# A change to a kernel

A Trainium2 kernel in Tile for eight cores. Each change is traced through the code before it is run; then its result is given, and at the end why.

## The inputs

From the reference program:

~~~python
kernel_name = 'mk_sandwich_d1_jaxref_r4_fad10a'
~~~

The reference program's inputs, by name, type and shape, before any split over the cores:

~~~text
L0_attn_x: bfloat16 [4, 1024, 256]
L0_attn_Wc_down: bfloat16 [256, 128]
L0_attn_Wq_up: bfloat16 [128, 256]
L0_attn_Wkv_up: bfloat16 [128, 32]
L0_attn_Wc_proj: bfloat16 [256, 256]
L0_ffn_centroids: bfloat16 [8, 256]
L0_ffn_ln_g: bfloat16 [8, 256]
L0_ffn_ln_b: bfloat16 [8, 256]
L0_ffn_W1: bfloat16 [8, 256, 1024]
L0_ffn_b1: bfloat16 [8, 1024]
L0_ffn_W2: bfloat16 [8, 1024, 256]
L0_ffn_b2: bfloat16 [8, 256]
~~~

## The kernel

This version passes the check below. Parts that the changes do not touch are left out, as marked.

~~~python
import contextlib
import ml_dtypes
import numpy as np
from concourse import mybir
import concourse.bass as bass
from concourse.libnrt import ArmIdentity
from concourse.kernels.custom_comms.operand import get_peer_info
dt = mybir.dt
AF = mybir.ActivationFunctionType
ALU = mybir.AluOpType
ET = mybir.EngineType
AX = mybir.AxisListType
F32, F16, BF = dt.float32, dt.float16, dt.bfloat16
EPS = 1e-5
GROUPS = [[0, 1], [2, 3]]
CAP = 64
NOV = 3
RANGE2 = 256.0
HIGH = 100000
AHEAD = 2
def input_shard_spec():
    return {"L0_attn_x": (("core_a", "core_b"), None, None)}
def _tables():
    p = np.arange(128)
    ident = np.eye(128)
    upper = (p[:, None] < p[None, :]).astype(np.float64)
    ones = np.ones((128, 128))
    iota = np.tile(np.arange(896)[None], (128, 1))
    blocks = np.zeros((128, 512))
    for e in range(8):
        blocks[e, 64 * e:64 * e + 64] = 1
    cols = np.stack([p + 128 * s for s in range(5)] + [0 * p, 640 + (p % 64), 0 * p, 0 * p, 0 * p], 1)
    const_d = np.tile((512 - 64 - 64 * np.arange(8))[None], (128, 1))
    t16 = np.concatenate([ident, upper, ones, iota, blocks, cols, const_d, p[:, None]], 1).astype(np.float16)
    offs = {}
    o = 0
    for n, w in (("ident", 128), ("upper", 128), ("ones", 128), ("iota", 896), ("blocks", 512), ("cols", 10), ("const_d", 8), ("pcol", 1)):
        offs[n] = (o, w)
        o += w
    tok = np.array([2 * (i % 64) + i // 64 for i in range(128)])
    mask = np.stack([(tok[:, None] <= 2 * np.arange(64)[None] + a) for a in range(2)]).astype(np.float16) * np.float16(65504)
    col = np.arange(-768, 1024)
    tok2 = 128 * (col // 128) + tok[col % 128]
    mask2 = np.stack([np.where(tok2[None] <= 2 * p[:, None] + a, 0.0, -1e30) for a in range(2)]).astype(ml_dtypes.bfloat16)
    return t16, offs, mask, mask2
def kernel(tc, ins, outs):
    nc = tc.nc
    out = outs[0]
    x = ins["L0_attn_x"]
    t16, offs, mask_np, mask2_np = _tables()
    d_t16 = nc.inline_tensor(t16, name="k_t16")
    d_mask = nc.inline_tensor(mask_np, name="k_mask")
    d_mask2 = nc.inline_tensor(mask2_np, name="k_mask2")
    with contextlib.ExitStack() as es:
        cst = es.enter_context(tc.tile_pool(name="cst", bufs=1))
        wk = es.enter_context(tc.tile_pool(name="wk", bufs=2))
        pp = es.enter_context(tc.tile_pool(name="pp", bufs=13))
        ps_s = es.enter_context(tc.tile_pool(name="ps_s", bufs=2, space=bass.MemoryType.PSUM))
        ps_v = es.enter_context(tc.tile_pool(name="ps_v", bufs=1, space=bass.MemoryType.PSUM))
        ps_w = es.enter_context(tc.tile_pool(name="ps_w", bufs=2, space=bass.MemoryType.PSUM))
        pro_es = contextlib.ExitStack()
        pro = pro_es.enter_context(tc.tile_pool(name="pro", bufs=1))
        def psum_v(dtype=F32):
            return ps_v.tile([128, 1024 if dtype == F32 else 2048], dtype, name="v", tag="v")
        PVs = [None, None]
        def psum_s():
            return ps_s.tile([128, 2, 512], F32, name="s", tag="s")
        def psum_w(dtype=F32):
            return ps_w.tile([128, 512 if dtype == F32 else 1024], dtype, name="w", tag="w")
        xt = pro.tile([128, 4, 2, 256], BF, name="xt")
        def load_x(j, eng):
            eng.dma_start(out=xt[:, j], in_=x[0, 256 * j:256 * j + 256, :].rearrange("(p s) d -> p s d", s=2))
        T16 = cst.tile([128, t16.shape[1]], F16, name="T16")
        wc = cst.tile([128, 2, 128], BF, name="wc")
        wq = cst.tile([128, 256], BF, name="wq")
        wkv = cst.tile([128, 32], BF, name="wkv")
# ... lines 77 to 87 left out
        mask = cst.tile([128, 64], F16, name="mask")
        xo = cst.tile([128, 4, 256], BF, name="xo")
        mask2 = pro.tile([128, 1792], BF, name="mask2")
        wp = cst.tile([128, 2, 256], BF, name="wp")
        cen = cst.tile([8, 256], BF, name="cen")
        lng = cst.tile([128, 256], BF, name="lng")
        lnb = cst.tile([128, 256], BF, name="lnb")
        b2 = cst.tile([128, 256], BF, name="b2")
        b1 = cst.tile([128, 1024], BF, name="b1")
        W1 = cst.tile([128, 8, 2, 1024], BF, name="W1")
        W2 = cst.tile([128, 8, 8, 256], BF, name="W2")
        mhalf = cst.tile([128, 8], F32, name="mhalf")
        nc.gpsimd.memset(mhalf[:], -0.5)
        wqp = cst.tile([128, 16, 32], BF, name="wqp")
        wkp = cst.tile([128, 4, 32], BF, name="wkp")
        v_sb = cst.tile([128, 8, 32], F16, name="v_sb")
        def zero(t):
            nc.gpsimd.memset(t.bitcast(dt.uint32), 0)
        zero(wkp[:].rearrange("p r c -> p (r c)"))
# ... lines 107 to 118 left out
        for dst, key in ((lng, "ln_g"), (lnb, "ln_b"), (b2, "b2"), (b1, "b1")):
# ... lines 120 to 122 left out
        for e in range(0, 8, 2):
            nc.sync.dma_start(out=W2[:, e:e + 2], in_=ins["L0_ffn_W2"][e:e + 2].rearrange("e (k p) d -> p e k d", p=128))
        def tab(n, rows=128):
            o, w = offs[n]
            return T16[0:rows, o:o + w]
        ident, upper, ones = tab("ident"), tab("upper"), tab("ones")
        xn = pro.tile([128, 4, 2, 256], F16, name="xn")
        xnT = pro.tile([128, 2, 4, 256], F16, name="xnT")
        latT = pro.tile([128, 4, 256], F16, name="latT")
        kT = cst.tile([128, 1024], F16, name="kT")
        qT = cst.tile([128, 4, 512], F16, name="qT")
        sqk = pro.tile([32, 1024], BF, name="sqk")
        sqq = pro.tile([128, 4, 512], BF, name="sqq")
        mv1 = cst.tile([128, 4, 2, 2], F32, name="mv1")
        rs1 = cst.tile([128, 4, 2], F32, name="rs1")
        latv = latT[:].rearrange("l j t -> l (j t)").rearrange("l (b c) -> l b c", c=128)
        def rsqrt(dst, src, on_act):
            if on_act:
                nc.scalar.activation(dst, src, AF.Ln)
                nc.scalar.activation(dst, dst, AF.Exp, scale=-0.5)
            else:
                n = src.shape[-1]
                nc.gpsimd.tensor_tensor(out=dst, in0=src, in1=mhalf[:, 0:n], op=ALU.pow)
        def copy(dst, src, on_act):
            if on_act:
                nc.scalar.copy(out=dst, in_=src)
            else:
                nc.vector.tensor_copy(out=dst, in_=src)
        def pro_stats(j, on_act):
            st = wk.tile([128, 2, 6], F32, name="st")
            for s in range(2):
                nc.vector.bn_stats(out=st[:, s], in_=xt[:, j, s])
            for s in range(2):
                nc.vector.bn_aggr(out=mv1[:, j, s], in_=st[:, s])
            nc.vector.tensor_scalar(rs1[:, j], mv1[:, j, :, 1], EPS, None, op0=ALU.add)
            rsqrt(rs1[:, j], rs1[:, j], on_act)
        def pro_norm(j):
            for s in range(2):
                nc.vector.tensor_scalar(xn[:, j, s], xt[:, j, s], mv1[:, j, s, 0:1], rs1[:, j, s:s + 1], op0=ALU.subtract, op1=ALU.mult)
        def pro_xT(j, act):
            pT = psum_w(F16)
            for k in range(2):
                for s in range(2):
                    nc.tensor.transpose(pT[:, (2 * k + s) * 128:(2 * k + s) * 128 + 128], xn[:, j, s, 128 * k:128 * k + 128], ident)
            for k in range(2):
                src = pT[:, 256 * k:256 * k + 256].rearrange("p (s h c) -> p h s c", s=2, h=2)
                dst = xnT[:, k, j].rearrange("p (h s c) -> p h s c", h=2, s=2)
                copy(dst, src, act and k == 0)
        def pro_lat(j, act):
            pl = psum_w()
            for k in range(2):
                nc.tensor.matmul(pl[:, 0:256], wc[:, k], xnT[:, k, j], start=(k == 0), stop=(k == 1))
            copy(latT[:, j], pl[:, 0:256], act)
        def pro_kv(j, act):
            pk = psum_w()
            nc.tensor.matmul(pk[:, 0:256], wkp[:].rearrange("p r c -> p (r c)"), latT[:, j], start=True, stop=True)
            for h in range(2):
                nc.tensor.matmul(pk[:, 256 + 16 * h:272 + 16 * h], latT[:, j, 128 * h:128 * h + 128], wkv[:, 16:32], start=True, stop=True)
            nc.vector.tensor_scalar(kT[:, 256 * j:256 * j + 256], pk[:, 0:256], kbias[:], None, op0=ALU.add)
            copy(v_sb[:, 2 * j:2 * j + 2, 1:17], pk[:, 256:288].rearrange("p (h c) -> p h c", h=2), act)
        def pro_q(jj, hg, act):
            pq = psum_w()
            for i in range(2):
                g = 2 * hg + i
                nc.tensor.matmul(pq[:, 256 * i:256 * i + 256], wqp[:, 4 * g:4 * g + 4].rearrange("p h c -> p (h c)"),
                                 latv[:, 4 * jj:4 * jj + 4, bass.ds(par * 64, 64)], start=True, stop=True)
            copy(qT[:, 2 * hg:2 * hg + 2, 256 * jj:256 * jj + 256], pq[:, 0:512].rearrange("p (g c) -> p g c", g=2), act)
        def squares_k():
            nc.vector.tensor_tensor(out=sqk[:], in0=kT[0:32], in1=kT[0:32], op=ALU.mult)
        def squares_q(jj):
            nc.vector.tensor_tensor(out=sqq[:, :, 256 * jj:256 * jj + 256], in0=qT[:, :, 256 * jj:256 * jj + 256], in1=qT[:, :, 256 * jj:256 * jj + 256], op=ALU.mult)
        def chunks(grp):
            q0, w = 128 * grp[0], 128 * len(grp)
            for kb in range(2 * grp[-1] + 2):
                c0 = max(q0, 64 * kb)
                n = q0 + w - c0
                gpc = 2 if n > 128 else 4
                for g0 in range(0, 4, gpc):
                    for rp in range(2):
                        yield kb, c0, n, gpc, g0, rp
        def score_exp(P, ch):
            kb, c0, n, gpc, g0, rp = ch
            sc = psum_s()
            for gi in range(gpc):
                for ri in range(2):
                    r = 2 * rp + ri
                    nc.tensor.matmul(sc[:, ri, gi * n:(gi + 1) * n], kT[32 * r:32 * r + 32, 128 * kb:128 * kb + 128],
                                     qT[32 * r:32 * r + 32, g0 + gi, c0:c0 + n], start=True, stop=True)
            nc.scalar.activation(P[:, :, 0:gpc * n], sc[:, :, 0:gpc * n], AF.Exp, scale=0.25)
        def newP():
            return pp.tile([128, 2, 512], F16, name="P", tag="P")
        def diag_mask(P, ch):
            kb, c0, n, gpc, g0, rp = ch
            if c0 == 64 * kb:
                pview = P[:, :, 0:gpc * n].rearrange("p r (g c) -> p r g c", g=gpc)
                nc.vector.tensor_tensor(out=pview[:, :, :, 0:64], in0=pview[:, :, :, 0:64],
                                        in1=mask[:].unsqueeze(1).unsqueeze(1).to_broadcast([128, 2, gpc, 64]), op=ALU.min)
        def add_values(pair, grp):
# ... lines 221 to 225 left out
            PV = PVs[gi_]
# ... lines 227 to 233 left out
        cT = cst.tile([128, 2, 8], BF, name="cT")
        gT = cst.tile([128, 2, 8], F32, name="gT")
        bT = cst.tile([128, 2, 8], F32, name="bT")
        def small_tables():
            pc = psum_w(BF)
            for k in range(2):
                for i, src in enumerate((cen, lng, lnb)):
                    nc.tensor.transpose(pc[:, 16 * i + 8 * k:16 * i + 8 * k + 8], src[0:8, 128 * k:128 * k + 128], identb[:])
            for i, dst in enumerate((cT, gT, bT)):
                nc.vector.tensor_copy(out=dst[:], in_=pc[:, 16 * i:16 * i + 16].rearrange("p (k e) -> p k e", k=2))
        def pairs(grp):
            chs = list(chunks(grp))
            return [(chs[i], chs[i + 1]) for i in range(0, len(chs), 2)]
# ... lines 247 to 250 left out
        kbias = cst.tile([128, 1], F32, name="kbias")
        nc.vector.tensor_reduce(out=kbias[:], in_=ident.rearrange("p (r c) -> p r c", r=4)[:, :, 16:17].rearrange("p r c -> p (r c)"), axis=AX.X, op=ALU.add)
        sel32 = cst.tile([128, 1], F32, name="sel32")
        nc.vector.tensor_reduce(out=sel32[:], in_=ident.rearrange("p (r c) -> p r c", r=4)[:, :, 0:16], axis=AX.XY, op=ALU.add)
        sel = cst.tile([128, 1], BF, name="sel")
        nc.vector.tensor_copy(out=sel[:], in_=sel32[:])
        ident32 = cst.tile([128, 128], F32, name="ident32")
        nc.gpsimd.tensor_copy(out=ident32[:], in_=ident)
        identb = cst.tile([8, 8], BF, name="identb")
# ... lines 260 to 279 left out
        A, B = GROUPS
        pairsA, pairsB = pairs(A), pairs(B)
        def scored(pair):
            res = []
            for ch in pair:
                P = newP()
                score_exp(P, ch)
                diag_mask(P, ch)
                res.append((P, ch))
            return tuple(res)
        def attend(todo, grp):
            prev = None
            for pair in todo:
                cur = scored(pair)
                if prev:
                    add_values(prev, grp)
                prev = cur
            return prev
        with tc.manual_schedule(engines={ET.PE}), tc.high_priority(offset=HIGH):
# ... lines 299 to 302 left out
        with tc.manual_schedule(engines={ET.PE}), tc.high_priority(offset=HIGH):
# ... lines 304 to 312 left out
        nm = wk.tile([128, 2], F32, name="nm")
# ... lines 314 to 318 left out
        nmr = wk.tile([1, 2], F32, name="nmr")
        nc.vector.tensor_reduce(out=nmr[:], in_=pnt[0:1, 0:256].rearrange("p (a b) -> p a b", a=2), axis=AX.X, op=ALU.max)
        safe = cst.tile([1, 1], dt.int32, name="safe")
        nc.vector.tensor_scalar(safe[:], nmr[:, 0:1], nmr[:, 1:2], RANGE2, op0=ALU.mult, op1=ALU.is_le)
        ok = nc.values_load(safe[0:1, 0:1], engines=[ET.PE, ET.Activation, ET.DVE, ET.Pool, ET.SP], min_val=0, max_val=1)
        with tc.If(ok == 0):
            nc.sync.dma_start(out=mask2[:], in_=d_mask2[bass.ds(par, 1)].rearrange("o p c -> (o p) c"))
            with tc.For_i(0, 4) as j:
                mrow = wk.tile([128, 4, 128], F16, name="mrow", bufs=1)
                nc.vector.memset(mrow[:], 0.0)
                mq = wk.tile([128, 4, 128], F16, name="mq", bufs=1)
                nc.vector.tensor_copy(out=mq[:], in_=qT[:, :, bass.ds(j * 128, 128)])
                mm = wk.tile([128, 1024], BF, name="mm", bufs=1)
# ... lines 332 to 341 left out
                for g in range(4):
                    nc.tensor.transpose(pm[:, 128 * g:128 * g + 128], mrow[:, g], ident)
                nc.vector.tensor_tensor(out=mq[:], in0=pm[:, 0:512].rearrange("p (g c) -> p g c", g=4), in1=mq[:], op=ALU.add)
                nc.vector.tensor_copy(out=qT[:, :, bass.ds(j * 128, 128)], in_=mq[:])
            add_values(attend(pairsA, A), A)
            for pair in ahead:
# ... lines 348 to 351 left out
        late = es.enter_context(tc.tile_pool(name="late", bufs=1))
# ... lines 353 to 356 left out
        W1x = late.tile([128, NOV, 2, 1024], BF, name="W1x")
        W2x = late.tile([128, NOV, 8, 256], BF, name="W2x")
        c32 = cst.tile([128, 10], F32, name="c32")
        tail = [False]
        flip = [0]
        wn = [0]
        spare = []
        def evac(dst, src, relu=False):
            flip[0] ^= 1
            if tail[0] and flip[0]:
                if relu:
                    nc.scalar.activation(dst, src, AF.Relu)
                else:
                    nc.scalar.copy(out=dst, in_=src)
            elif relu:
                nc.vector.tensor_scalar(dst, src, 0.0, None, op0=ALU.max)
            else:
                nc.vector.tensor_copy(out=dst, in_=src)
        def work():
            wn[0] += 1
            if tail[0] and wn[0] % 3:
                if not spare:
                    sc = psum_s()
                    spare.extend([sc[:, 0], sc[:, 1]])
                return spare.pop(0)
            return psum_w()
        nsl = 512 + CAP * NOV
        ne = CAP * NOV
        V = [{}, {}]
        def front(gi_, grp):
            nt = len(grp)
            PV = PVs[gi_]
            small = psum_v if tail[0] else psum_w
            G = f"g{gi_}"
            t_sb = cst.tile([128, nt, 256], F32, name="t_" + G)
            xln = cst.tile([128, nt, 256], F16, name="xln_" + G)
            xn4 = cst.tile([128, nt, 256], F16, name="xn4_" + G)
            OH = cst.tile([128, nt, 8], F16, name="OH_" + G)
            cc = cst.tile([128, nt], F32, name="cc_" + G)
            idx = cst.tile([128, nt], F32, name="idx_" + G)
            yu = wk.tile([128, 4, 256], F16, name="yu", bufs=1)
            for hb in range(2):
                if tail[0] and hb == 0:
                    nc.scalar.mul(out=yu[:, 0:2], in_=PV[:, 0:2], mul=1.0 / 256)
                else:
                    nc.vector.tensor_scalar(yu[:, 2 * hb:2 * hb + 2], PV[:, 2 * hb:2 * hb + 2], 1.0 / 256, None, op0=ALU.mult)
            yield
            pu = small(F16)
            for t in range(nt):
# ... lines 406 to 408 left out
            rden = wk.tile([128, nt, 16], F32, name="rden", bufs=1)
            nc.vector.reciprocal(rden[:], puv[:, :, :, 0])
            y = wk.tile([128, nt, 16, 16], F16, name="y", bufs=1)
# ... lines 412 to 419 left out
            yT = wk.tile([128, 2 * nt, 128], F16, name="yT", bufs=1)
# ... lines 421 to 423 left out
            st2 = wk.tile([128, nt, 6], F32, name="st2")
            mv2 = wk.tile([128, nt, 2], F32, name="mv2")
            rs2 = wk.tile([128, nt], F32, name="rs2")
# ... lines 427 to 436 left out
            st3 = wk.tile([128, nt, 6], F32, name="st3")
            mv3 = wk.tile([128, nt, 2], F32, name="mv3")
            ve3 = wk.tile([128, 2, nt], F32, name="ve3")
            rs3 = wk.tile([128, 2, nt], F32, name="rs3")
# ... lines 441 to 460 left out
            xT = wk.tile([128, 4, 128], F16, name="xT", bufs=1)
# ... lines 462 to 467 left out
            lg = wk.tile([128, nt, 8], F32, name="lg")
            nc.vector.tensor_copy(out=lg[:], in_=plg[:, 0:8 * nt].rearrange("p (t e) -> p t e", e=8))
            ix = wk.tile([128, nt, 8], dt.uint32, name="ix")
            mx = wk.tile([128, nt, 8], F32, name="mx")
# ... lines 472 to 477 left out
                nc.vector.tensor_scalar(OH[:, t], tab("iota")[:, 0:8], idx[:, t:t + 1], None, op0=ALU.is_equal)
# ... lines 479 to 487 left out
            slot = cst.tile([128, nt], F32, name="slot_" + G)
            rk = wk.tile([128, 2, nt], F32, name="rk")
            tmp = wk.tile([128, nt, 8], F32, name="tmp")
            nc.vector.tensor_tensor(out=tmp[:], in0=OH[:], in1=prk[:, 0:8 * nt].rearrange("p (t e) -> p t e", e=8), op=ALU.mult)
            nc.vector.tensor_reduce(out=rk[:, 0], in_=tmp[:], axis=AX.X, op=ALU.add)
            cnt = wk.tile([128, 8], F32, name="cnt")
            nc.vector.tensor_copy(out=cnt[:], in_=prk[:, 8 * nt:8 * nt + 8])
            novf = wk.tile([128, 8], F32, name="novf")
            nc.vector.tensor_scalar(novf[:], cnt[:], float(CAP), None, op0=ALU.is_gt)
            for k in range(2, NOV + 1):
                nc.vector.scalar_tensor_tensor(novf[:], cnt[:], float(CAP * k), novf[:], op0=ALU.is_gt, op1=ALU.add)
            incl = wk.tile([128, 8], F32, name="incl")
            nc.vector.tensor_tensor_scan(incl[:], ones[:, 0:8], novf[:], 0.0, op0=ALU.mult, op1=ALU.add)
            exi = cst.tile([1, 8], dt.int32, name="exi_" + G)
            exc = wk.tile([128, NOV, 8], F32, name="exc")
            exf = cst.tile([128, NOV], F32, name="exf_" + G)
            nc.vector.tensor_tensor(out=exc[:], in0=incl[:].unsqueeze(1).to_broadcast([128, NOV, 8]),
                                    in1=tab("iota")[:, 0:NOV].unsqueeze(2).to_broadcast([128, NOV, 8]), op=ALU.is_le)
            nc.vector.tensor_reduce(out=exf[:], in_=exc[:], axis=AX.X, op=ALU.add)
            nc.vector.tensor_scalar(exf[:], exf[:], 7.0, None, op0=ALU.min)
            nc.vector.tensor_copy(out=exi[:, 0:NOV], in_=exf[0:1])
            for k in range(NOV):
                ex = nc.sync.value_load(exi[0:1, k:k + 1], min_val=0, max_val=7)
                nc.sync.dma_start(out=W1x[:, k], in_=ins["L0_ffn_W1"][bass.ds(ex, 1)].rearrange("o (k p) f -> p (o k) f", p=128))
                nc.sync.dma_start(out=W2x[:, k], in_=ins["L0_ffn_W2"][bass.ds(ex, 1)].rearrange("o (k p) d -> p (o k) d", p=128))
            V[gi_].update(locals())
            dd = wk.tile([128, 8], F32, name="dd")
            nc.vector.tensor_tensor(out=dd[:], in0=incl[:], in1=novf[:], op=ALU.subtract)
            nc.vector.scalar_tensor_tensor(dd[:], dd[:], float(CAP), tab("const_d"), op0=ALU.mult, op1=ALU.add)
            tmp2 = wk.tile([128, nt, 8], F32, name="tmp2")
            nc.vector.tensor_tensor(out=tmp2[:], in0=OH[:], in1=dd[:].unsqueeze(1).to_broadcast([128, nt, 8]), op=ALU.mult)
            nc.vector.tensor_reduce(out=rk[:, 1], in_=tmp2[:], axis=AX.X, op=ALU.add)
            nc.vector.scalar_tensor_tensor(slot[:], rk[:, 0], float(CAP), rk[:, 1], op0=ALU.is_ge, op1=ALU.mult)
            nc.vector.tensor_tensor(out=slot[:], in0=slot[:], in1=rk[:, 0], op=ALU.add)
            nc.vector.scalar_tensor_tensor(slot[:], idx[:], float(CAP), slot[:], op0=ALU.mult, op1=ALU.add)
            V[gi_].update(locals())
            yield
        def dispatch(gi_, grp):
            nt = len(grp)
            v = V[gi_]
            slot, exf, xn4 = v["slot"], v["exf"], v["xn4"]
            Pm = late.tile([128, nt, nsl], F16, name="Pm")
            for t in range(nt):
                nc.vector.tensor_scalar(Pm[:, t], tab("iota")[:, 0:nsl], slot[:, t:t + 1], None, op0=ALU.is_equal)
            oho = late.tile([128, NOV, CAP], F16, name="oho")
            nc.vector.tensor_tensor(out=oho[:], in0=exf[:].unsqueeze(2).to_broadcast([128, NOV, CAP]),
                                    in1=tab("pcol").unsqueeze(1).to_broadcast([128, NOV, CAP]), op=ALU.is_equal)
            ohf = oho[:].rearrange("p k c -> p (k c)")
            yield
            yield
            xs = late.tile([128, 2, nsl], F16, name="xs")
            for k in range(2):
                pd = work()
                for t in range(nt):
                    nc.tensor.matmul(pd[:, 0:512], xn4[:, t, 128 * k:128 * k + 128], Pm[:, t, 0:512], start=(t == 0), stop=(t == nt - 1))
                nc.vector.tensor_tensor(out=xs[:, k, 0:512].rearrange("p (e c) -> p e c", e=8), in0=pd[:, 0:512].rearrange("p (e c) -> p e c", e=8),
                                        in1=gT[:, k].unsqueeze(2).to_broadcast([128, 8, 64]), op=ALU.mult)
                nc.vector.tensor_tensor(out=xs[:, k, 0:512], in0=xs[:, k, 0:512], in1=bx[:, k], op=ALU.add)
                yield
            ne = CAP * NOV
            pg = work()
            for k in range(2):
                nc.tensor.matmul(pg[:, ne * k:ne * k + ne], lng[:, 128 * k:128 * k + 128], ohf, start=True, stop=True)
            gx = wk.tile([128, 2 * ne], F32, name="gx", bufs=1)
            evac(gx[:], pg[:, 0:2 * ne])
            pd = work()
            for k in range(2):
                for t in range(nt):
                    nc.tensor.matmul(pd[:, ne * k:ne * k + ne], xn4[:, t, 128 * k:128 * k + 128], Pm[:, t, 512:nsl], start=(t == 0), stop=(t == nt - 1))
            xe = wk.tile([128, 2 * ne], F32, name="xe", bufs=1)
            nc.vector.tensor_tensor(out=xe[:], in0=pd[:, 0:2 * ne], in1=gx[:], op=ALU.mult)
            pb = work()
            for k in range(2):
                nc.tensor.matmul(pb[:, ne * k:ne * k + ne], lnb[:, 128 * k:128 * k + 128], ohf, start=True, stop=True)
            nc.vector.tensor_tensor(out=xs[:, :, 512:nsl], in0=pb[:, 0:2 * ne].rearrange("p (k c) -> p k c", k=2), in1=xe[:].rearrange("p (k c) -> p k c", k=2), op=ALU.add)
            yield
            V[gi_].update(locals())
        def begin(gi_):
            V[gi_]["hT"] = late.tile([128, 8, nsl], F16, name="hT")
            V[gi_]["ysb"] = late.tile([128, 6, 256], F16, name="ysb", bufs=2)
        def fixed(gi_, grp):
            v = V[gi_]
            xs, hT, ysb = v["xs"], v["hT"], v["ysb"]
            for f in range(8):
                ph = work()
                nc.tensor.matmul(ph[:, 0:512], b1[:, 128 * f:128 * f + 128], tab("blocks"), start=True, stop=False, skip_group_check=True)
                for e in range(8):
                    for k in range(2):
                        nc.tensor.matmul(ph[:, 64 * e:64 * e + 64], W1[:, e, k, 128 * f:128 * f + 128], xs[:, k, 64 * e:64 * e + 64],
                                         start=False, stop=(k == 1), skip_group_check=True)
                    if e == 3:
                        yield
                evac(hT[:, f, 0:512], ph[:, 0:512], relu=True)
                yield
            for ep in range(4):
                py2 = work()
                nc.tensor.matmul(py2[:, 0:256], tab("blocks")[:, 128 * ep:128 * ep + 128], b2[:], start=True, stop=False, skip_group_check=True)
                for f in range(8):
                    for i in range(2):
                        e = 2 * ep + i
                        nc.tensor.matmul(py2[64 * i:64 * i + 64, 0:256], hT[:, f, 64 * e:64 * e + 64], W2[:, e, f], start=False, stop=(f == 7), skip_group_check=True)
                    if f == 3:
                        yield
                evac(ysb[:, ep], py2[:, 0:256])
                yield
        def extra(gi_, grp):
            v = V[gi_]
            xs, hT, ysb, ohf = v["xs"], v["hT"], v["ysb"], v["ohf"]
            for f0 in range(0, 8, 2):
                ph = work()
                for f in range(f0, f0 + 2):
                    o = ne * (f - f0)
                    nc.tensor.matmul(ph[:, o:o + ne], b1[:, 128 * f:128 * f + 128], ohf, start=(f == f0), stop=False, skip_group_check=True)
                    for b in range(NOV):
                        for k in range(2):
                            nc.tensor.matmul(ph[:, o + 64 * b:o + 64 * b + 64], W1x[:, b, k, 128 * f:128 * f + 128], xs[:, k, 512 + 64 * b:576 + 64 * b],
                                             start=False, stop=(k == 1), skip_group_check=True)
                evac(hT[:, f0:f0 + 2, 512:nsl], ph[:, 0:2 * ne].rearrange("p (f c) -> p f c", f=2), relu=True)
                yield
            for b0 in range(0, NOV, 2):
                nb = min(2, NOV - b0)
                py2 = work()
                nc.tensor.matmul(py2[0:64 * nb, 0:256], ohf[:, 64 * b0:64 * (b0 + nb)], b2[:], start=True, stop=False, skip_group_check=True)
                for f in range(8):
                    for i in range(nb):
                        o = 512 + 64 * (b0 + i)
                        nc.tensor.matmul(py2[64 * i:64 * i + 64, 0:256], hT[:, f, o:o + 64], W2x[:, b0 + i, f], start=False, stop=(f == 7), skip_group_check=True)
                evac(ysb[0:64 * nb, 4 + b0 // 2], py2[0:64 * nb, 0:256])
            yield
        def unsort(gi_, grp):
            nt = len(grp)
            v = V[gi_]
            slot = v["slot"]
            psl = work()
            for t in range(nt):
                dg = wk.tile([128, 128], F16, name="dg")
                nc.vector.tensor_scalar(dg[:], ident, slot[:, t:t + 1], None, op0=ALU.mult)
                nc.tensor.matmul(psl[:, 128 * t:128 * t + 128], ones, dg[:], start=True, stop=True)
            srow = late.tile([128, 128 * nt], F16, name="srow", bufs=2)
            evac(srow[:], psl[:, 0:128 * nt])
            PT = late.tile([128, 6, 128 * nt], F16, name="PT", bufs=2)
            for s in range(4):
                nc.vector.tensor_scalar(PT[:, s], srow[:], c32[:, s:s + 1], None, op0=ALU.is_equal)
            nc.vector.tensor_scalar(PT[:, 4], srow[:], c32[:, 4:5], None, op0=ALU.is_equal)
            nc.vector.tensor_scalar(PT[0:64, 5], srow[0:64], c32[0:64, 6:7], None, op0=ALU.is_equal)
            yield
            V[gi_].update(locals())
        def finish(gi_, grp):
            nt = len(grp)
            G = f"g{gi_}"
            v = V[gi_]
            PT, ysb, xln, cc, t_sb = v["PT"], v["ysb"], v["xln"], v["cc"], v["t_sb"]
            og = cst.tile([128, nt, 256], BF, name="og_" + G)
            pm = work()
            mv4 = wk.tile([128, nt, 2], F32, name="mv4")
            rs4 = wk.tile([128, nt], F32, name="rs4")
            c4 = wk.tile([128, nt], F32, name="c4")
            for t in range(nt):
                dst = pm[:, 256 * t:256 * t + 256]
                nc.tensor.matmul(dst, ident, xln[:, t], start=True, stop=False)
                for s in range(5):
                    nc.tensor.matmul(dst, PT[:, s, 128 * t:128 * t + 128], ysb[:, s], start=False, stop=False)
                nc.tensor.matmul(dst, PT[0:64, 5, 128 * t:128 * t + 128], ysb[0:64, 5], start=False, stop=True)
            st4 = wk.tile([128, nt, 6], F32, name="st4")
            for t in range(nt):
                nc.vector.bn_stats(out=st4[:, t], in_=pm[:, 256 * t:256 * t + 256])
                nc.vector.bn_aggr(out=mv4[:, t], in_=st4[:, t])
            nc.vector.tensor_scalar(rs4[:], mv4[:, :, 1], EPS, None, op0=ALU.add)
            rsqrt(rs4[:], rs4[:], tail[0])
            yield
            yield
            nc.vector.tensor_tensor(out=c4[:], in0=mv4[:, :, 0], in1=rs4[:], op=ALU.mult)
            nc.vector.tensor_tensor(out=c4[:], in0=c4[:], in1=cc[:], op=ALU.add)
            w4 = wk.tile([128, nt, 256], F32, name="w4", bufs=1)
            for t in range(nt):
                nc.vector.tensor_scalar(w4[:, t], pm[:, 256 * t:256 * t + 256], rs4[:, t:t + 1], c4[:, t:t + 1], op0=ALU.mult, op1=ALU.subtract)
                nc.vector.tensor_tensor(out=og[:, t], in0=w4[:, t], in1=t_sb[:, t], op=ALU.add)
            yield
            every = evs[gi_]
            with tc.collective(replica_groups=[list(range(8))], shared_outs=[every[:]], sems=1, alternate_barrier_sems=True) as col:
                (recv,) = col.sems
                for arm in tc.SwitchCoreId([ET.Pool], n=128):
                    r = arm.logical % 8
                    root = by_logical[arm.logical - r]
                    if r != 0:
                        pi = get_peer_info(arm.pa, root.pa)
                        col.remote_dma(every[:, r].rearrange("p t d -> p (t d)"), og[:].rearrange("p t d -> p (t d)"), remote_sem=recv, pid=pi.peer_pid, routing_id=pi.peer_routing_id, dma_engine_mask=pi.peer_dma_mask)
                    else:
                        col.wait_entry_barrier(synchronizes=[every[:]])
                        tot = sum(bin(get_peer_info(by_logical[arm.logical + k].pa, root.pa).peer_dma_mask).count("1") for k in range(1, 8))
                        col.wait_inc(recv, tot, acquire=[every[:]])
            ov = out.rearrange("b (j p s) d -> p b s j d", j=4, s=2)
            oeng = nc.scalar if gi_ else nc.sync
            for t, j in enumerate(grp):
                oeng.dma_start(out=ov[:, 0, 0, j], in_=og[:, t])
            for r in range(1, 8):
                (oeng if r % 2 else nc.sync).dma_start(out=ov[:, r // 2, r % 2, grp[0]:grp[-1] + 1], in_=every[:, r])
        evs = []
        for i, grp in enumerate(GROUPS):
            if i == 0:
                every = late.tile([128, 8, len(grp), 256], BF, name="every")
                zero(every[:].rearrange("p r t d -> p (r t d)"))
            evs.append(every)
        nc.vector.tensor_copy(out=c32[:], in_=tab("cols"))
        bx = late.tile([128, 2, 512], F16, name="bx")
        nc.gpsimd.tensor_copy(out=bx[:].rearrange("p k (e c) -> p k e c", e=8), in_=bT[:].unsqueeze(3).to_broadcast([128, 2, 8, 64]))
        fA = front(0, A)
        next(fA)
        with tc.manual_schedule(engines={ET.PE}), tc.high_priority(offset=HIGH):
            for pair in pairsB[AHEAD:]:
                ahead.append(scored(pair))
                add_values(ahead.pop(0), B)
            while ahead:
                add_values(ahead.pop(0), B)
        def run(*gens):
            for g in gens:
                for _ in g:
                    pass
        run(fA, dispatch(0, A))
        tail[0] = True
        begin(0)
        run(extra(0, A), fixed(0, A))
        with tc.high_priority(offset=HIGH):
            run(front(1, B))
        begin(1)
        with tc.high_priority(offset=HIGH // 2):
            run(dispatch(1, B))
        with tc.high_priority(offset=HIGH // 4):
            run(unsort(0, A), finish(0, A))
        run(fixed(1, B), extra(1, B), unsort(1, B), finish(1, B))
~~~

## The check

Each version is built for the chip and then run in the instruction-level simulator with its race detector on. The run must end, and the outputs must be finite and agree with the reference within bounds. A version can fail by a data race, a semaphore race, a deadlock, NaN or inf, wrong values, a read of memory that it has not written, or a refusal by the build. The simulator fills memory that was never written with NaN and refuses most reads of bytes that still belong to an earlier tile. Tile gives a tile its slot at its first write; tiles of one tag take their slots in the order in which the code first writes them, while other ready work may be reordered; a deadlock over slots is found when the kernel is built. The race detector takes semaphore waits and drains, with what follows from them, as order. Queue order serves between TensorE's matmuls and transposes, except in the row-tile case below; on another engine it does not order a compute instruction's write after an earlier compute instruction's read, whatever the distance. It also counts as data races, when nothing orders them, two engines on one PSUM bank and 32-partition quadrant, reads included; two matmuls from different row tiles of one tiling mode into one bank and quadrant; and two Pool instructions in which different Q7 cores both read or both write the same 16 partitions, the cores being counted from each operand's start partition. A wait on an engine's compute instruction covers its earlier compute instructions. Most reads of SBUF or PSUM bytes last written under another tensor's name are refused, padding included.

## Change 1, to the kernel above

~~~diff
--- before.py
+++ after.py
@@ -29,12 +29,17 @@
     blocks = np.zeros((128, 512))
     for e in range(8):
         blocks[e, 64 * e:64 * e + 64] = 1
-    cols = np.stack([p + 128 * s for s in range(5)] + [0 * p, 640 + (p % 64), 0 * p, 0 * p, 0 * p], 1)
+    row = np.array([32 * (e % 4) + e // 4 for e in range(8)])
+    perm = np.zeros((128, 128))
+    perm[np.arange(8), row] = 1
+    blocks2 = np.zeros((128, 512))
+    blocks2[row] = blocks[:8]
+    cols = np.stack([p + 128 * s for s in range(5)] + [576 + p], 1)
     const_d = np.tile((512 - 64 - 64 * np.arange(8))[None], (128, 1))
-    t16 = np.concatenate([ident, upper, ones, iota, blocks, cols, const_d, p[:, None]], 1).astype(np.float16)
+    t16 = np.concatenate([ident, upper, ones, iota, blocks, cols, const_d, p[:, None], perm, blocks2], 1).astype(np.float16)
     offs = {}
     o = 0
-    for n, w in (("ident", 128), ("upper", 128), ("ones", 128), ("iota", 896), ("blocks", 512), ("cols", 10), ("const_d", 8), ("pcol", 1)):
+    for n, w in (("ident", 128), ("upper", 128), ("ones", 128), ("iota", 896), ("blocks", 512), ("cols", 6), ("const_d", 8), ("pcol", 1), ("perm", 128), ("blocks2", 512)):
         offs[n] = (o, w)
         o += w
     tok = np.array([2 * (i % 64) + i // 64 for i in range(128)])
@@ -354,16 +359,15 @@
         for k in range(128):
             a = ArmIdentity(k, n=128)
             by_logical[a.logical] = a
-        W1x = late.tile([128, NOV, 2, 1024], BF, name="W1x")
-        W2x = late.tile([128, NOV, 8, 256], BF, name="W2x")
-        c32 = cst.tile([128, 10], F32, name="c32")
+        WxA = late.tile([128, NOV, 4, 1024], BF, name="Wx")
+        c32 = cst.tile([128, 6], F32, name="c32")
         tail = [False]
         flip = [0]
         wn = [0]
         spare = []
-        def evac(dst, src, relu=False):
+        def evac(dst, src, relu=False, dve=False):
             flip[0] ^= 1
-            if tail[0] and flip[0]:
+            if tail[0] and flip[0] and not dve:
                 if relu:
                     nc.scalar.activation(dst, src, AF.Relu)
                 else:
@@ -388,6 +392,10 @@
             PV = PVs[gi_]
             small = psum_v if tail[0] else psum_w
             G = f"g{gi_}"
+            if gi_:
+                Wx = [[pp.tile([128, 1024], BF, name="P", tag="P") for _ in range(4)] for _ in range(NOV)]
+            else:
+                Wx = [[WxA[:, b, i] for i in range(4)] for b in range(NOV)]
             t_sb = cst.tile([128, nt, 256], F32, name="t_" + G)
             xln = cst.tile([128, nt, 256], F16, name="xln_" + G)
             xn4 = cst.tile([128, nt, 256], F16, name="xn4_" + G)
@@ -506,10 +514,14 @@
             nc.vector.tensor_reduce(out=exf[:], in_=exc[:], axis=AX.X, op=ALU.add)
             nc.vector.tensor_scalar(exf[:], exf[:], 7.0, None, op0=ALU.min)
             nc.vector.tensor_copy(out=exi[:, 0:NOV], in_=exf[0:1])
+            nc.vector.tensor_copy(out=exi[:, NOV:NOV + 1], in_=incl[0:1, 7:8])
             for k in range(NOV):
                 ex = nc.sync.value_load(exi[0:1, k:k + 1], min_val=0, max_val=7)
-                nc.sync.dma_start(out=W1x[:, k], in_=ins["L0_ffn_W1"][bass.ds(ex, 1)].rearrange("o (k p) f -> p (o k) f", p=128))
-                nc.sync.dma_start(out=W2x[:, k], in_=ins["L0_ffn_W2"][bass.ds(ex, 1)].rearrange("o (k p) d -> p (o k) d", p=128))
+                for i in range(2):
+                    nc.sync.dma_start(out=Wx[k][i][:, :], in_=ins["L0_ffn_W1"][bass.ds(ex, 1), 128 * i:128 * i + 128].rearrange("o p f -> p (o f)"))
+                for i in range(2):
+                    nc.sync.dma_start(out=Wx[k][2 + i][:, :].rearrange("p (k d) -> p k d", k=4),
+                                      in_=ins["L0_ffn_W2"][bass.ds(ex, 1), 512 * i:512 * i + 512].rearrange("o (k p) d -> p (o k) d", p=128))
             V[gi_].update(locals())
             dd = wk.tile([128, 8], F32, name="dd")
             nc.vector.tensor_tensor(out=dd[:], in0=incl[:], in1=novf[:], op=ALU.subtract)
@@ -544,75 +556,94 @@
                                         in1=gT[:, k].unsqueeze(2).to_broadcast([128, 8, 64]), op=ALU.mult)
                 nc.vector.tensor_tensor(out=xs[:, k, 0:512], in0=xs[:, k, 0:512], in1=bx[:, k], op=ALU.add)
                 yield
-            ne = CAP * NOV
-            pg = work()
-            for k in range(2):
-                nc.tensor.matmul(pg[:, ne * k:ne * k + ne], lng[:, 128 * k:128 * k + 128], ohf, start=True, stop=True)
-            gx = wk.tile([128, 2 * ne], F32, name="gx", bufs=1)
-            evac(gx[:], pg[:, 0:2 * ne])
-            pd = work()
-            for k in range(2):
-                for t in range(nt):
-                    nc.tensor.matmul(pd[:, ne * k:ne * k + ne], xn4[:, t, 128 * k:128 * k + 128], Pm[:, t, 512:nsl], start=(t == 0), stop=(t == nt - 1))
-            xe = wk.tile([128, 2 * ne], F32, name="xe", bufs=1)
-            nc.vector.tensor_tensor(out=xe[:], in0=pd[:, 0:2 * ne], in1=gx[:], op=ALU.mult)
-            pb = work()
-            for k in range(2):
-                nc.tensor.matmul(pb[:, ne * k:ne * k + ne], lnb[:, 128 * k:128 * k + 128], ohf, start=True, stop=True)
-            nc.vector.tensor_tensor(out=xs[:, :, 512:nsl], in0=pb[:, 0:2 * ne].rearrange("p (k c) -> p k c", k=2), in1=xe[:].rearrange("p (k c) -> p k c", k=2), op=ALU.add)
-            yield
             V[gi_].update(locals())
         def begin(gi_):
             V[gi_]["hT"] = late.tile([128, 8, nsl], F16, name="hT")
             V[gi_]["ysb"] = late.tile([128, 6, 256], F16, name="ysb", bufs=2)
+        nbT = late.tile([128, 4, 8], F32, name="nbT")
+        bsel = late.tile([128, 4, 8, 32], BF, name="bsel")
+        b2p = late.tile([128, 256], F16, name="b2p")
+        def fold_b1():
+            zero(bsel[:].rearrange("p f e c -> p (f e c)"))
+            pb = psum_w(BF)
+            for i in range(4):
+                nc.tensor.transpose(pb[:, 8 * i:8 * i + 8], b1[0:8, 256 * i:256 * i + 128], identb[:])
+            pbv = pb[:, 0:32].rearrange("p (f e) -> p f e", e=8)
+            nc.vector.tensor_scalar(nbT[:], pbv, -1.0, None, op0=ALU.mult)
+            for g in range(2):
+                nc.vector.tensor_copy(out=bsel[:, :, 4 * g:4 * g + 4, g], in_=pbv[:, :, 4 * g:4 * g + 4])
+            p2 = psum_w()
+            nc.tensor.matmul(p2[:, 0:256], tab("perm"), b2[:], start=True, stop=False, skip_group_check=True)
+            for i in range(4):
+                for g in range(2):
+                    for c in range(4):
+                        nc.tensor.matmul(p2[32 * c:32 * c + 32, 0:256], bsel[:, i, c + 4 * g], W2[:, c + 4 * g, 2 * i],
+                                         start=False, stop=(i == 3 and g == 1), skip_group_check=True)
+            nc.vector.tensor_copy(out=b2p[:], in_=p2[:, 0:256])
         def fixed(gi_, grp):
             v = V[gi_]
             xs, hT, ysb = v["xs"], v["hT"], v["ysb"]
             for f in range(8):
                 ph = work()
-                nc.tensor.matmul(ph[:, 0:512], b1[:, 128 * f:128 * f + 128], tab("blocks"), start=True, stop=False, skip_group_check=True)
+                if f % 2:
+                    nc.tensor.matmul(ph[:, 0:512], b1[:, 128 * f:128 * f + 128], tab("blocks"), start=True, stop=False, skip_group_check=True)
                 for e in range(8):
                     for k in range(2):
                         nc.tensor.matmul(ph[:, 64 * e:64 * e + 64], W1[:, e, k, 128 * f:128 * f + 128], xs[:, k, 64 * e:64 * e + 64],
-                                         start=False, stop=(k == 1), skip_group_check=True)
-                    if e == 3:
-                        yield
-                evac(hT[:, f, 0:512], ph[:, 0:512], relu=True)
+                                         start=(f % 2 == 0 and e == 0 and k == 0), stop=(k == 1), skip_group_check=True)
+                if f % 2:
+                    nc.scalar.activation(hT[:, f, 0:512], ph[:, 0:512], AF.Relu)
+                else:
+                    nc.vector.tensor_tensor(out=hT[:, f, 0:512].rearrange("p (e c) -> p e c", e=8), in0=ph[:, 0:512].rearrange("p (e c) -> p e c", e=8),
+                                            in1=nbT[:, f // 2].unsqueeze(2).to_broadcast([128, 8, 64]), op=ALU.max)
                 yield
             for ep in range(4):
                 py2 = work()
-                nc.tensor.matmul(py2[:, 0:256], tab("blocks")[:, 128 * ep:128 * ep + 128], b2[:], start=True, stop=False, skip_group_check=True)
+                nc.tensor.matmul(py2[:, 0:256], tab("blocks2")[:, 128 * ep:128 * ep + 128], b2p[:], start=True, stop=False, skip_group_check=True)
                 for f in range(8):
                     for i in range(2):
                         e = 2 * ep + i
                         nc.tensor.matmul(py2[64 * i:64 * i + 64, 0:256], hT[:, f, 64 * e:64 * e + 64], W2[:, e, f], start=False, stop=(f == 7), skip_group_check=True)
-                    if f == 3:
-                        yield
                 evac(ysb[:, ep], py2[:, 0:256])
                 yield
-        def extra(gi_, grp):
+        def extra(gi_, grp, b0, nb, dve=False):
             v = V[gi_]
-            xs, hT, ysb, ohf = v["xs"], v["hT"], v["ysb"], v["ohf"]
-            for f0 in range(0, 8, 2):
+            nt = len(grp)
+            xs, hT, ysb, xn4, Pm, Wx = (v[k] for k in ("xs", "hT", "ysb", "xn4", "Pm", "Wx"))
+            ohb = v["ohf"][:, 64 * b0:64 * (b0 + nb)]
+            n = 64 * nb
+            s0 = 512 + 64 * b0
+            pg = work()
+            for i, src in enumerate((lng, lnb)):
+                for k in range(2):
+                    nc.tensor.matmul(pg[:, n * (2 * i + k):n * (2 * i + k + 1)], src[:, 128 * k:128 * k + 128], ohb, start=True, stop=True)
+            gx = wk.tile([128, 2, 2, 128], F32, name="gx", bufs=1)
+            evac(gx[:, :, :, 0:n], pg[:, 0:4 * n].rearrange("p (i k c) -> p i k c", i=2, k=2), dve=dve)
+            pd = work()
+            for k in range(2):
+                for t in range(nt):
+                    nc.tensor.matmul(pd[:, n * k:n * k + n], xn4[:, t, 128 * k:128 * k + 128], Pm[:, t, s0:s0 + n], start=(t == 0), stop=(t == nt - 1))
+            xe = wk.tile([128, 2, 128], F32, name="xe", bufs=1)
+            nc.vector.tensor_tensor(out=xe[:, :, 0:n], in0=pd[:, 0:2 * n].rearrange("p (k c) -> p k c", k=2), in1=gx[:, 0, :, 0:n], op=ALU.mult)
+            nc.vector.tensor_tensor(out=xs[:, :, s0:s0 + n], in0=xe[:, :, 0:n], in1=gx[:, 1, :, 0:n], op=ALU.add)
+            nf = 8 // nb
+            for f0 in range(0, 8, nf):
                 ph = work()
-                for f in range(f0, f0 + 2):
-                    o = ne * (f - f0)
-                    nc.tensor.matmul(ph[:, o:o + ne], b1[:, 128 * f:128 * f + 128], ohf, start=(f == f0), stop=False, skip_group_check=True)
-                    for b in range(NOV):
+                for f in range(f0, f0 + nf):
+                    o = n * (f - f0)
+                    nc.tensor.matmul(ph[:, o:o + n], b1[:, 128 * f:128 * f + 128], ohb, start=(f == f0), stop=False, skip_group_check=True)
+                    for b in range(nb):
                         for k in range(2):
-                            nc.tensor.matmul(ph[:, o + 64 * b:o + 64 * b + 64], W1x[:, b, k, 128 * f:128 * f + 128], xs[:, k, 512 + 64 * b:576 + 64 * b],
+                            nc.tensor.matmul(ph[:, o + 64 * b:o + 64 * b + 64], Wx[b0 + b][k][:, 128 * f:128 * f + 128], xs[:, k, s0 + 64 * b:s0 + 64 * b + 64],
                                              start=False, stop=(k == 1), skip_group_check=True)
-                evac(hT[:, f0:f0 + 2, 512:nsl], ph[:, 0:2 * ne].rearrange("p (f c) -> p f c", f=2), relu=True)
-                yield
-            for b0 in range(0, NOV, 2):
-                nb = min(2, NOV - b0)
-                py2 = work()
-                nc.tensor.matmul(py2[0:64 * nb, 0:256], ohf[:, 64 * b0:64 * (b0 + nb)], b2[:], start=True, stop=False, skip_group_check=True)
-                for f in range(8):
-                    for i in range(nb):
-                        o = 512 + 64 * (b0 + i)
-                        nc.tensor.matmul(py2[64 * i:64 * i + 64, 0:256], hT[:, f, o:o + 64], W2x[:, b0 + i, f], start=False, stop=(f == 7), skip_group_check=True)
-                evac(ysb[0:64 * nb, 4 + b0 // 2], py2[0:64 * nb, 0:256])
+                evac(hT[:, f0:f0 + nf, s0:s0 + n], ph[:, 0:512].rearrange("p (f c) -> p f c", f=nf), relu=True, dve=dve)
+            py2 = work()
+            nc.tensor.matmul(py2[0:n, 0:256], ohb, b2[:], start=True, stop=False, skip_group_check=True)
+            for f in range(8):
+                for i in range(nb):
+                    o = s0 + 64 * i
+                    nc.tensor.matmul(py2[64 * i:64 * i + 64, 0:256], hT[:, f, o:o + 64], Wx[b0 + i][2 + f // 4][:, 256 * (f % 4):256 * (f % 4) + 256], start=False, stop=(f == 7), skip_group_check=True)
+            evac(ysb[0:n, 4 + min(b0, 1)], py2[0:n, 0:256], dve=dve)
             yield
         def unsort(gi_, grp):
             nt = len(grp)
@@ -626,31 +657,39 @@
             srow = late.tile([128, 128 * nt], F16, name="srow", bufs=2)
             evac(srow[:], psl[:, 0:128 * nt])
             PT = late.tile([128, 6, 128 * nt], F16, name="PT", bufs=2)
-            for s in range(4):
-                nc.vector.tensor_scalar(PT[:, s], srow[:], c32[:, s:s + 1], None, op0=ALU.is_equal)
-            nc.vector.tensor_scalar(PT[:, 4], srow[:], c32[:, 4:5], None, op0=ALU.is_equal)
-            nc.vector.tensor_scalar(PT[0:64, 5], srow[0:64], c32[0:64, 6:7], None, op0=ALU.is_equal)
+            for s in range(6):
+                rows = 64 if s == 4 else 128
+                nc.vector.tensor_scalar(PT[0:rows, s], srow[0:rows], c32[0:rows, s:s + 1], None, op0=ALU.is_equal)
             yield
             V[gi_].update(locals())
+        def back(gi_, grp, last=False):
+            v = V[gi_]
+            PT, ysb, xln = v["PT"], v["ysb"], v["xln"]
+            if not last:
+                v["pm"] = psum_v()
+            for t in range(len(grp)):
+                dst = v["pm"][:, 512 * t:512 * t + 256]
+                cols = slice(128 * t, 128 * t + 128)
+                if last:
+                    nc.tensor.matmul(dst, PT[:, 5, cols], ysb[:, 5], start=False, stop=True, skip_group_check=True)
+                    continue
+                nc.tensor.matmul(dst, ident, xln[:, t], start=True, stop=False, skip_group_check=True)
+                for s in (4, 0, 1, 2, 3):
+                    rows = 64 if s == 4 else 128
+                    nc.tensor.matmul(dst, PT[0:rows, s, cols], ysb[0:rows, s], start=False, stop=(s == 3), skip_group_check=True)
+            yield
         def finish(gi_, grp):
             nt = len(grp)
             G = f"g{gi_}"
             v = V[gi_]
-            PT, ysb, xln, cc, t_sb = v["PT"], v["ysb"], v["xln"], v["cc"], v["t_sb"]
+            cc, t_sb, pm = v["cc"], v["t_sb"], v["pm"]
             og = cst.tile([128, nt, 256], BF, name="og_" + G)
-            pm = work()
             mv4 = wk.tile([128, nt, 2], F32, name="mv4")
             rs4 = wk.tile([128, nt], F32, name="rs4")
             c4 = wk.tile([128, nt], F32, name="c4")
-            for t in range(nt):
-                dst = pm[:, 256 * t:256 * t + 256]
-                nc.tensor.matmul(dst, ident, xln[:, t], start=True, stop=False)
-                for s in range(5):
-                    nc.tensor.matmul(dst, PT[:, s, 128 * t:128 * t + 128], ysb[:, s], start=False, stop=False)
-                nc.tensor.matmul(dst, PT[0:64, 5, 128 * t:128 * t + 128], ysb[0:64, 5], start=False, stop=True)
             st4 = wk.tile([128, nt, 6], F32, name="st4")
             for t in range(nt):
-                nc.vector.bn_stats(out=st4[:, t], in_=pm[:, 256 * t:256 * t + 256])
+                nc.vector.bn_stats(out=st4[:, t], in_=pm[:, 512 * t:512 * t + 256])
                 nc.vector.bn_aggr(out=mv4[:, t], in_=st4[:, t])
             nc.vector.tensor_scalar(rs4[:], mv4[:, :, 1], EPS, None, op0=ALU.add)
             rsqrt(rs4[:], rs4[:], tail[0])
@@ -660,7 +699,7 @@
             nc.vector.tensor_tensor(out=c4[:], in0=c4[:], in1=cc[:], op=ALU.add)
             w4 = wk.tile([128, nt, 256], F32, name="w4", bufs=1)
             for t in range(nt):
-                nc.vector.tensor_scalar(w4[:, t], pm[:, 256 * t:256 * t + 256], rs4[:, t:t + 1], c4[:, t:t + 1], op0=ALU.mult, op1=ALU.subtract)
+                nc.vector.tensor_scalar(w4[:, t], pm[:, 512 * t:512 * t + 256], rs4[:, t:t + 1], c4[:, t:t + 1], op0=ALU.mult, op1=ALU.subtract)
                 nc.vector.tensor_tensor(out=og[:, t], in0=w4[:, t], in1=t_sb[:, t], op=ALU.add)
             yield
             every = evs[gi_]
@@ -704,14 +743,25 @@
                 for _ in g:
                     pass
         run(fA, dispatch(0, A))
+        fold_b1()
         tail[0] = True
+        def nov(gi_):
+            return nc.values_load(V[gi_]["exi"][0:1, NOV:NOV + 1], engines=[ET.PE, ET.DVE], min_val=0, max_val=NOV)
+        novA = nov(0)
         begin(0)
-        run(extra(0, A), fixed(0, A))
+        run(fixed(0, A), extra(0, A, 0, 1))
         with tc.high_priority(offset=HIGH):
             run(front(1, B))
         begin(1)
         with tc.high_priority(offset=HIGH // 2):
             run(dispatch(1, B))
+        run(unsort(0, A), back(0, A))
+        novB = nov(1)
+        with tc.If(novA > 1):
+            run(extra(0, A, 1, 2, dve=True), back(0, A, last=True))
         with tc.high_priority(offset=HIGH // 4):
-            run(unsort(0, A), finish(0, A))
-        run(fixed(1, B), extra(1, B), unsort(1, B), finish(1, B))
+            run(finish(0, A))
+        run(fixed(1, B), extra(1, B, 0, 1), unsort(1, B), back(1, B))
+        with tc.If(novB > 1):
+            run(extra(1, B, 1, 2, dve=True), back(1, B, last=True))
+        run(finish(1, B))
~~~

### Trace

1. Hunks in order.
- `_tables`: `cols` shrinks to 6 columns; `perm` (128) and `blocks2` (512) are appended to `T16`.
- `WxA` [128, 3, 4, 1024] BF replaces `W1x` and `W2x`; `c32` has 6 columns; `evac` gains `dve`.
- `front`: group 1 takes twelve `pp` tiles of tag `P`; `exi` column 3 takes `incl[0:1, 7:8]`; the weight DMAs are split.
- `dispatch`: the overflow part of `xs` (columns 512 to 703) is removed.
- `fold_b1` adds `nbT`, `bsel` and `b2p`, with a `w` PSUM tile in BF and one in F32.
- `fixed`: even `f` drops the bias matmul and uses `max`; `extra` takes `b0, nb` and fills the overflow `xs` itself.
- `unsort`, `back`, `finish`: new slot ranges, with `pm` moved to tag `v`.
- Driver: `extra(0, A, 1, 2)` moves into `tc.If(novA > 1)`, placed after `dispatch(1, B)`.

2. Do the table widths match? `cols` stacks five columns plus one, so 6, as `("cols", 6)` says; `perm` is 128 and `blocks2` 512, in concatenation order. `c32` copies `tab("cols")`, 6 to 6. Closed.

3. Do the new slot ranges cover 512 to 703? Column 4 is p+512, used with rows 0:64, giving 512 to 575. Column 5 is 576+p over 128 rows, giving 576 to 703. `ysb[0:n, 4 + min(b0, 1)]` gives index 4 with 64 rows for `b0=0`, and index 5 with 128 rows for `b0=1, nb=2`. `back` reads 64 rows of index 4, and index 5 only with `last`. Every row read is written.

4. Is the bias fold right? max(h, -b) + b equals relu(h + b). Even f = 2i takes `b1[0:8, 256 * i:256 * i + 128]`, the bias of f = 2i. For expert e = c + 4g, `bsel[:, i, e, g]` is the only nonzero column, so its product lands in row 32c+g, which is `row[e]` = 32*(e%4)+e//4. `perm` places `b2` there and `blocks2` reads there. The first matmul starts the bank over 128 partitions and the later ones accumulate per quadrant. Expert 5 gives c=1, g=1, row 33; `row[5]` = 32+1. The arithmetic closes.

5. Does an even `f` in `fixed` lose its start? Only e=0, k=0 has `start=True`, which clears the bits of the bank over the quadrants written (PSUM page of the Trainium skill). e=1, k=0 then finds clear bits and overwrites, and k=1 adds. For e=7 the same. Closed.

6. Do the sizes in `extra` fit a bank? `nb=1`: n=64, `pg` uses 256 columns, `nf=8`, `ph` uses 512. `nb=2`: n=128, `pg` uses 512, `pd` 256, `nf=4`, `ph` 512. The four `pg` groups open and close one after another. All fit.

7. Are the `P` tiles legal? A [128, 1024] BF tile is 2048 bytes, as is [128, 2, 512] F16. Twelve are requested of 13, and the adds that read the B probabilities precede `front(1, B)`. No blockage is found there.

8. Does `pm` in tag `v` (one slot) collide? `front(1, B)` uses `small = psum_v` before `back(0, A)` takes it; the next user is `back(1, B)`, after `finish(0, A)` has read it. The code order is consistent. `v["pm"]` uses columns 0:256 and 512:768, one bank per `t`. `last` accumulates with bits still set. Closed.

9. Do the engines inside the If match `novA`? It is loaded for PE and DVE. With `dve=True`, `evac` takes the vector branches; `extra` otherwise uses only `nc.tensor` and `nc.vector`. Closed. Is `exi` column 3 written before the load? Yes, by `tensor_copy(out=exi[:, NOV:NOV + 1], ...)`.

10. Space: `WxA` is 24576 bytes, as `W1x` plus `W2x` were (12288 each). `gx` grows by 512, `xe` shrinks by 512. `bsel` adds 2048, `nbT` 128, `b2p` 512, `T16` 1264. The growth is about 4 KB; the total cannot be formed with lines left out.

11. Do tiles of group A outlive group B's reuse of their slots? `late = ...tile_pool(name="late", bufs=1)`. `Pm`, `oho` and `xs` are `late.tile(...)` without a `bufs` override, so each has one slot. Each `dispatch` call makes a new tile under the same tag.
- `dispatch(0, A)`: `Pm` A, `oho` A and `xs` A take the slots.
- `extra(0, A, 0, 1)` reads `Pm`, `ohf`, `xs` of A.
- `dispatch(1, B)`: `nc.vector.tensor_scalar(Pm[:, t], ...)` is the first write of `Pm` B. It needs `Pm` A released.
- Later, `extra(0, A, 1, 2, dve=True)` fetches `xn4, Pm, ...` from `V[0]`, reads `Pm[:, t, s0:s0 + n]` with s0=576, n=128, uses `v["ohf"]`, and writes and reads `xs` of A.

So the release of `Pm` A depends on matmuls written after `dispatch(1, B)`. In the old order the reads of `Pm` A all stood in `dispatch(0, A)`, before `dispatch(1, B)`, so the release preceded the new write.

12. Could the scheduler simply delay `Pm` B until after the If? The PSUM tags answer. Assuming the left-out lines of `front` call no `work()`, `wn` runs: `dispatch(0)` 1, 2; `fixed(0)` 3 to 14; `extra(0, A, 0, 1)` `pg`, `pd`, `ph`, `py2` 15 to 18; `dispatch(1, B)` 19, 20; `unsort(0)` 21; `extra(0, A, 1, 2)` 22 to 26. In the tail, calls with `wn % 3` nonzero come in pairs from one `psum_s` tile: 4 and 5, 16 and 17, 19 and 20, then 22 and 23. The tile of 22/23 must be first written after that of 19/20. The tile of 19/20 is first written by `nc.tensor.matmul(pd[:, 0:512], xn4[...], Pm[:, t, 0:512], ...)`, which needs `Pm` B. `Pm` B needs the release of `Pm` A, and that needs the `pd` matmuls of call 23, in the tile of 22/23. The chain closes on itself.

Were the `wn` phase different, the same tag order would mostly still bind, and the If is scheduled as a discrete unit. `oho` and `xs` make the same demand: `xs` A is written by `out=xs[:, :, s0:s0 + n]` inside the If, after `xs` B's first write in code.

13. Does the runtime condition rescue it? No: the slot order is settled when the kernel is built, whatever `novA` is. `high_priority(offset=HIGH // 2)` on `dispatch(1, B)` changes preference only. A silent overwrite is not the expected form either, since Tile issues a slot only after its release.

14. Remaining places: `hT` also has one slot, but `fixed(1, B)` first writes B's after the If, so it is sound; `ysb`, `PT` and `srow` have two.

15. Weighing: the arithmetic, tables and banks hold. The single-slot `Pm`, `oho` and `xs` of A are still in use after B must take their slots, a cycle met at build time and before any value is computed. The forecast is a slot deadlock.

Verdict before the run: it deadlocks (chance of passing: 4 in 100).

### Result

The version deadlocked.

~~~text
concourse.bass_interp.DeadlockException: Deadlock detected!
Tile oho_1923 (needed by I-1924, InstTensorTensor from kernel.py::545) is waiting for a slot of tag 'oho' (without tag= or offset=, a tile's tag is its name) of pool 'late' (bufs=1); all of that tag's slots are held by oho_1404.
Tile Pm_1920 (needed by I-1921, InstTensorScalarPtr from kernel.py::543) is waiting for a slot of tag 'Pm' (without tag= or offset=, a tile's tag is its name) of pool 'late' (bufs=1); all of that tag's slots are held by Pm_1401.
Tile v_2518 (needed by I-2519, InstMatmult from kernel.py::676) is waiting for a slot of tag 'v' (without tag= or offset=, a tile's tag is its name) of pool 'ps_v' (bufs=1); all of that tag's slots are held by v_1951.
If the tiles on a line above must be live at the same time, raise bufs= for their tag or give some of them another tag.
Core 0, ins I-1927, InstMatmult from kernel.py::554 deadlocked waiting for instruction I-1921, InstTensorScalarPtr from kernel.py::543 to complete in instruction I-1927
Core 0, ins I-1928, InstMatmult from kernel.py::554 deadlocked waiting for instruction I-1922, InstTensorScalarPtr from kernel.py::543 to complete in instruction I-1928
Core 0, ins I-1928, InstMatmult from kernel.py::554 deadlocked waiting for instruction I-1927, InstMatmult from kernel.py::554 to start in instruction I-1928
Core 0, ins I-1929, InstTensorTensor from kernel.py::555 deadlocked waiting for instruction I-1928, InstMatmult from kernel.py::554 to complete in instruction I-1929
Core 0, ins I-1930, InstTensorTensor from kernel.py::557 deadlocked waiting for instruction I-1929, InstTensorTensor from kernel.py::555 to complete in instruction I-1930
Core 0, ins I-1931, InstMatmult from kernel.py::554 deadlocked waiting for instruction I-1929, InstTensorTensor from kernel.py::555 to complete in instruction I-1931
[cut]
~~~

## Trying a fix

Steps 11 and 12 found this fault: `Pm_1920` and `oho_1923` of `dispatch(1, B)` wait for `Pm_1401` and `oho_1404`, which `extra(0, A, 1, 2, dve=True)` still needs. `v_2518` waits downstream, behind `v_1951`, until `finish(0, A)`. Group A's conditional readers must come before B's first writes.

~~~diff
--- before.py
+++ after.py
@@ -754,10 +754,10 @@
             run(front(1, B))
         begin(1)
-        with tc.high_priority(offset=HIGH // 2):
-            run(dispatch(1, B))
         run(unsort(0, A), back(0, A))
         novB = nov(1)
         with tc.If(novA > 1):
             run(extra(0, A, 1, 2, dve=True), back(0, A, last=True))
+        with tc.high_priority(offset=HIGH // 2):
+            run(dispatch(1, B))
         with tc.high_priority(offset=HIGH // 4):
             run(finish(0, A))
~~~

After the move, the last uses of A's `Pm`, `oho` and `xs` precede B's first writes, so each single slot can be released; `hT` keeps that order too. No byte is added, whereas second slots would cost 6016 bytes per partition in a budget that already looks tight. The new risk is a `psum_s` tile shared by `unsort(0, A)` and the first call inside the If. A fault that the deadlock hid, in the Ifs or in `fold_b1`, remains possible. Chance of passing: 71 in 100.

The patched version passed the check.

The pass confirms that putting A's conditional block before `dispatch(1, B)` frees the slots, so the patch cures the fault; the patched version was not run on a chip. It gives up `dispatch(1, B)` ahead of the If. "must come before B's first writes" holds only with one slot per tag; second slots could also serve. The tight budget and the shared `psum_s` tile are guesses resting on left-out lines.

## Why change 1 failed

The rule comes from how Tile gives slots: a tile takes its slot at its first write, and a tag with one slot serves a later tile only after the last use of the earlier one. A last use written behind that first write needs a second slot or another tag, or has to move in front of it, unless the scheduler can take it earlier by itself; here it stood in an If, which is scheduled as one unit, and the build found no such order. Before the change `Pm` of A was last read in `dispatch(0, A)`, and all of `extra(0, A)` and `fixed(0, A)` stood in front of `dispatch(1, B)`, which protected `oho` and `xs`.

On a chip. The build stops while the instructions are being ordered, so no program exists and nothing reaches a chip.

The trace in hindsight. The forecast of a slot deadlock was right, and by the real cause: step 11 decided it.

Step 10 has one false figure: it says "`T16` 1264", but 128 + 512 columns added and 4 removed make 636, times 2 bytes is 1272; nothing turns on it.

Step 12 rests on a stated assumption that left-out `front` lines call no `work()`. Its counts 19/20 and 22/23 recount correctly under it, but the printed part of the message names no `s` tile, so that link stays likely. The failing run settles that the scheduler did not delay B's tiles past the If.

Step 11's `xs` demand is sound in the code though unlisted; the patched version meets it with the same move. Its pass bears out the arithmetic, tables and banks of steps 2 to 6 within what the check tests.

To carry over. When a change moves a later use of one group's tiles behind code that first writes the next group's tiles of the same tag, list every tile the moved block reads or writes and check that its tag has a slot for both, or that the moved use can still be scheduled before the next group's first write.
